# A change to a kernel

A Trainium2 kernel in raw Bass. Each change is traced through the code before it is run; then its result is given, and at the end why.

## The inputs

From the reference program:

~~~python
kernel_name = 'mk_vit_tower_d4_tok_img256_r4_57e772'
~~~

The reference program's inputs, by name, type and shape:

~~~text
x: float32 [128, 64, 64, 3]
L0_tok_input_grid: float32 [64, 64, 2]
L0_tok_P_w: float32 [5, 32]
L0_tok_P_b: float32 [32]
L0_tok_spec_wr: float32 [4, 32, 32, 16, 16]
L0_tok_spec_wi: float32 [4, 32, 32, 16, 16]
L0_tok_conv_w: float32 [4, 32, 32, 3, 3]
L0_tok_conv_b: float32 [4, 32]
L0_tok_Q1_w: float32 [32, 32]
L0_tok_Q1_b: float32 [32]
L0_tok_Q2_w: float32 [32, 1]
L0_tok_Q2_b: float32 [1]
L0_attn_Wq: float32 [64, 64]
L0_attn_bq: float32 [64]
L0_attn_Wk: float32 [64, 64]
L0_attn_bk: float32 [64]
L0_attn_Wv: float32 [64, 64]
L0_attn_bv: float32 [64]
L0_attn_Wl: float32 [64, 64]
L0_attn_bl: float32 [64]
L0_attn_gamma: float32 [64]
L0_attn_beta: float32 [64]
L0_ffn_ln1_w: float32 [64]
L0_ffn_ln2_w: float32 [64]
L0_ffn_wq: float32 [64, 64]
L0_ffn_wk: float32 [32, 64]
L0_ffn_wv: float32 [32, 64]
L0_ffn_wo: float32 [64, 64]
L0_ffn_router_w: float32 [8, 64]
L0_ffn_w1: float32 [8, 170, 64]
L0_ffn_w2: float32 [8, 64, 170]
L0_ffn_w3: float32 [8, 170, 64]
L1_attn_ln1_g: float32 [64]
L1_attn_ln1_b: float32 [64]
L1_attn_qkv_w: float32 [64, 192]
L1_attn_qkv_b: float32 [192]
L1_attn_bias_table: float32 [1023]
L1_attn_scale: float32 []
L1_attn_proj_w: float32 [64, 64]
L1_attn_proj_b: float32 [64]
L1_attn_ln2_g: float32 [64]
L1_attn_ln2_b: float32 [64]
L1_ffn_W1: float32 [64, 256]
L1_ffn_b1: float32 [256]
L1_ffn_Wg: float32 [256, 8]
L1_ffn_bg: float32 [8]
L1_ffn_Wd: float32 [8, 256, 64]
L1_ffn_bd: float32 [8, 64]
L2_attn_ln1_g: float32 [64]
L2_attn_ln1_b: float32 [64]
L2_attn_Wx: float32 [64, 256]
L2_attn_bx: float32 [256]
L2_attn_Wq: float32 [32, 4]
L2_attn_Wk: float32 [32, 4]
L2_attn_Wv: float32 [32, 32]
L2_attn_Wo: float32 [256, 64]
L2_attn_bo: float32 [64]
L2_attn_ln2_g: float32 [64]
L2_attn_ln2_b: float32 [64]
L2_attn_W1: float32 [64, 256]
L2_attn_b1: float32 [256]
L2_attn_W2: float32 [256, 64]
L2_attn_b2: float32 [64]
L2_ffn_sW1: float32 [64, 64]
L2_ffn_sb1: float32 [64]
L2_ffn_sW2: float32 [64, 128]
L2_ffn_sb2: float32 [128]
L2_ffn_sW3: float32 [128, 64]
L2_ffn_sb3: float32 [64]
L2_ffn_eW1: float32 [4, 64, 128]
L2_ffn_eb1: float32 [4, 128]
L2_ffn_eW2: float32 [4, 128, 64]
L2_ffn_eb2: float32 [4, 64]
L2_ffn_eW3: float32 [4, 64, 64]
L2_ffn_eb3: float32 [4, 64]
L2_ffn_gW: float32 [64, 4]
L2_ffn_gb: float32 [4]
L3_attn_Wq: float32 [64, 512]
L3_attn_Wk: float32 [64, 512]
L3_attn_Wv: float32 [64, 512]
L3_attn_Wo: float32 [512, 64]
L3_ffn_Wg: float32 [64, 8]
L3_ffn_bg: float32 [8]
L3_ffn_W1: float32 [8, 64, 128]
L3_ffn_b1: float32 [8, 128]
L3_ffn_W2: float32 [8, 128, 64]
L3_ffn_b2: float32 [8, 64]
~~~

## The kernel

This version passes the check below. Parts that the changes do not touch are left out, as marked.

~~~python
import numpy as np
import concourse.bass as bass
from concourse import mybir
from contextlib import ExitStack
F32 = mybir.dt.float32
ACT = mybir.ActivationFunctionType
ALU = mybir.AluOpType
AX = mybir.AxisListType
IMGS, ROWS, COLS, WID, LAYERS = 128, 64, 64, 32, 4
MX, MY = 16, 16
J = ROWS // 2
PIX = J * COLS
MODES = 2 * MX * MY
CH = 512
PAIRS = IMGS // 2
XT = IMGS * 6 // 128
ET = 2 + XT
# ... lines 18 to 22 left out
def tokenizer_constants():
# ... lines 24 to 26 left out
    fwd = np.zeros((4, 32, 4, 4, 2, 2, 8, 8))
    inv = np.zeros((8, 8, 2, 4, 2, 16, 32))
    for k, (px, py) in enumerate(cls):
        kx, ky = 2 * a + px, 2 * a + py
        row = 2 * (4 * p[None, :, None] + j4[:, None, None]) + s[None, None, :]
        ang = 2 * np.pi * (kx[:, None] * row[:, None, :, :, None, None] / ROWS
                           + ky * w[None, :, None, None, None, None] / COLS)
        fwd[:, :, :, k, :, 0], fwd[:, :, :, k, :, 1] = np.cos(ang), -np.sin(ang)
        c = np.where(ky == 0, 1.0, 2.0)[:, None, None, None] / (ROWS * COLS)
        row = 2 * np.arange(16)[None, :] + s[:, None]
        ang = 2 * np.pi * (kx[:, None, None, None, None] * row[:, :, None] / ROWS
                           + ky[:, None, None, None] * w / COLS)
        inv[:, :, 0, k], inv[:, :, 1, k] = c * np.cos(ang), -c * np.sin(ang)
    sign = np.where(np.arange(128) // 32 % 2 == 0, 1.0, -1.0).reshape(128, 1)
    return (np.ascontiguousarray(fwd.reshape(128, 4, 4, 2, 128), np.float32),
            np.ascontiguousarray(inv.reshape(128, 4, 2, CH), np.float32),
            np.ascontiguousarray(sign, np.float32), np.eye(128, dtype=np.float32))
def build_tokenizer(nc, x_pairs, grid_rows, embed_w, embed_b, spec_uv, conv_w, conv_b, q1_w, q1_b, q2_w, q2_b,
                    fwd_dram, inv_dram, sign_dram, eye_dram, tok, h_dram, g_dram, m_dram):
    with ExitStack() as ctx:
        sb = lambda n, s: ctx.enter_context(nc.sbuf_tensor(n, s, F32))
        pb = lambda n, k: ctx.enter_context(nc.psum_tensor(n, [128, k, CH], F32))
        sem = lambda n: ctx.enter_context(nc.semaphore(n))
        PADDED = PIX + 2 * COLS
        spectra = sb("spectra", [128, IMGS * 128])
        g_img = spectra[:].rearrange("p (n m) -> p n m", n=IMGS)
        rows_flat = sb("rows_in", [128, 2 * PADDED])
# ... lines 54 to 60 stand in the diff
        inverse = work[:, 0:2048].rearrange("p (y g h x) -> p y g h x", y=2, g=4, h=2)
        spectral = work[:, 2048:4096]
        plane_of = [spectra[:, 2304 * t:2304 * t + 2304] if t < 7 else work[:, 0:2304] for t in range(ET)]
        planes = [ap[:, 0:PLANE] for ap in plane_of]
        inner = [ap[:, PITCH + 1:PITCH + 1 + J * PITCH].rearrange("p (j w) -> p j w", w=PITCH)[:, :, 0:COLS]
# ... lines 66 to 74 stand in the diff
        eye = sb("eye", [128, 128])
        sign = sb("sign", [128, 1])
        expand_bd = sb("expand_bd", [128, 64])
        embed_t = sb("embed_t", [128, 32])
        x_conv = sb("x_conv", [128, 64])
        conv_bd = sb("conv_bd", [128, 3, 64])
        conv_t = sb("conv_taps", [128, 3, 3, WID])
        conv_bias = sb("conv_bias", [128, 1])
        q1_t = sb("q1_taps", [128, 32])
        q1_bias = sb("q1_bias", [128, 1])
# ... lines 85 to 95 stand in the diff
        grid_pad = scratch("grid_pad", (2, 3, PLANE))
        x_slots = scratch("x_slots", (IMGS, 4, 3, RUN))
# ... lines 98 to 104 stand in the diff
        expand_in = sem("expansion_loaded")
        late_in = sem("late_constants_loaded")
        zeroed = sem("tiles_zeroed")
        pads_zeroed = sem("pads_zeroed")
        conv_in = sem("conv_weights_loaded")
        q_ready = sem("q_bias_scaled")
        basis_in = sem("basis_loaded")
        tile_in = [sem(f"tile_loaded{t}") for t in range(ET)]
# ... lines 113 to 124 left out
        z_done = sem("z_done")
# ... lines 126 to 128 left out
        a_copied = sem("inverse_copied")
        l1_done = sem("inverse_summed")
        h_new = sem("h_new")
        flip_done = sem("flip_done")
        turned_copied = sem("turned_copied")
        rows_folded = sem("rows_folded")
        cols_folded = sem("cols_folded")
        fwd_done = sem("fwd_done")
        g_ready = sem("g_ready")
        h_stored = [sem(f"h_stored{u}") for u in range(2)]
        g_stored = [sem(f"g_stored{u}") for u in range(2)]
        q1_done = sem("q1_done")
        q1_scaled = sem("q1_scaled")
        q1_leaky = sem("q1_leaky")
# ... lines 143 to 157 stand in the diff
                eng.wait_ge(signal, value)
        def pe_need(pe, signal, value):
            if not (isinstance(value, int) and value <= 0):
                pe.wait_ge(signal, value)
                pe.nop(nofuse=True)
        def sp_need(sp, signal, value):
            need(sp, signal, value)
            sp.wait_ge(zeroed, NZERO)
        def looped(eng, start, end):
            return nc.Fori(start, end, engines=bass.OrderedEngineSet([eng.engine]),
                           hint_back_edge=eng.engine == mybir.EngineType.PE)
        def over_layer(eng, body):
            body(0)
            with looped(eng, 1, NP - 1) as i:
                body(i)
            body(NP - 1)
        def over_head(eng, body):
            body(0)
            body(1)
            with looped(eng, 2, NP - 1) as i:
                body(i)
            body(NP - 1)
        is_first = lambda n: isinstance(n, int) and n == 0
        is_last = lambda n: isinstance(n, int) and n == PAIRS - 1
        tile_s = lambda t: t if t < 2 else (t - 2) // 3
        XSTORES = 16 * (ET // 2)
        x_tiles = x_pairs.rearrange("n (a p) x -> p (n a) x", a=2)
        def sp_embed_loads(sp):
            for t in range(2):
                sp.wait_ge(zeroed, 2 * t + 2)
                sp.dma_start(inner[t][0:2, :, :],
                             grid_rows[2 * t:2 * t + 2, :].rearrange("p (j w) -> p j w", w=COLS)).then_inc(tile_in[t], 16)
            sp.dma_start(eye[:], eye_dram).then_inc(basis_in, 16)
            for t in range(2, ET):
                sp.wait_ge(zeroed, 3 + t)
                sp.dma_start(inner[t], x_tiles[t - 2, :, :].rearrange("p (j w) -> p j w", w=COLS)).then_inc(tile_in[t], 16)
                if t == 2:
                    sp.dma_start(fwd[:], fwd_dram).then_inc(basis_in, 16)
        def sp_store_plane(sp, t):
            sp.wait_ge(tile_in[t], 16)
            sp.wait_ge(zeroed, NZERO)
# ... lines 199 to 202 left out
        def sp_store_spectrum(sp, t):
            sp.wait_ge(g_ready, t + 1)
            sp.wait_ge(zeroed, NZERO)
            if t < 2:
                sp.dma_start(grid_spec[3 * t:3 * t + 3, :, :].rearrange("p r m -> p (r m)"),
                             modes_out[t % 2][0:3, :]).then_inc(g_stored[t % 2], 16)
            else:
                sp.dma_start(x_spec[:, t - 2, :, :].rearrange("g r m -> g (r m)"), modes_out[t % 2][:])\
                    .then_inc(g_stored[t % 2], 16)
        def sp_slot(sp, slot):
            start, rows = ROW_START[slot], ROW_SET[slot]
            sp.wait_ge(pad_stored, 16 * ET)
# ... lines 215 to 218 left out
        def sp_expansion(sp):
            for ri in range(2):
                for s in range(2):
                    cols = slice(32 * ri, 32 * ri + 32)
                    at = 6 * s + ri
                    sp.dma_start(expand_bd[at:at + 5:2, cols], embed_w[2:5, :]).then_inc(expand_in, 16)
                    sp.dma_start(expand_bd[at + 12:at + 15:2, cols], embed_w[0:2, :]).then_inc(expand_in, 16)
                    sp.dma_start(expand_bd[at + 16:at + 17, cols], embed_b.rearrange("(o c) -> o c", o=1)).then_inc(expand_in, 16)
# ... lines 227 to 229 left out
        def sp_late_constants(sp, r):
            column = lambda ap: ap.rearrange("(c o) -> c o", o=1)
            part, at = slice(32 * r, 32 * r + 32), 3 * r
# ... lines 233 to 255 left out
        def sp_grid_modes(sp):
            for u in range(2):
                sp.wait_ge(g_stored[u], 16)
            for g in range(4):
                at = 32 * g + 12
# ... lines 261 to 263 left out
        def sp_embed_stores(sp):
# ... lines 265 to 268 left out
            sp.wait_ge(pad_stored, 16 * ET)
            for u in range(2):
                sp.wait_ge(g_stored[u], XSTORES)
# ... lines 272 to 274 left out
        def sp_grid_rows(sp, u):
            for dx in range(3):
                at = 32 * dx + 12
                sp.dma_start(x_rows[u][at:at + 12, :, 0:SPAN],
                             grid_slots.rearrange("r k x -> (r k) x")[:, dx:dx + SPAN].unsqueeze(1).broadcast_to([12, 2, SPAN])).then_inc(grid_rows_in[u], 16)
        def sp_x_rows(sp, u, n):
            for dx in range(3):
                sp.dma_start(x_rows[u][32 * dx:32 * dx + 12, :, 0:SPAN],
                             x_slots[bass.ds(2 * n, 2), :, :, dx:dx + SPAN].rearrange("a r c x -> (r c) a x"))\
                    .then_inc(x_rows_in[u], 16)
        def sp_h_rows(sp, u, n):
            for h in range(2):
                at = COLS + PIX // 2 * h
                sp.dma_start(rows_in[u][:, at:at + PIX // 2].rearrange("c (p x) -> c p x", p=4),
                             h_in[bass.ds(n, 1), h, :, :, :].rearrange("n c p x -> (n c) p x")).then_inc(rows_loaded[u], 16)
        def sp_conv_weights(sp, l):
            layer = lambda dy: conv_w[bass.ds(l, 1), dy, :, :, :].rearrange("l c x o -> (l c) x o")
            for a in range(2):
                for s in range(2):
                    at = 32 * (2 * a + s)
                    for so in range(2):
                        sp.dma_start(conv_t[at:at + 32, :, so, :], layer(s - so + 1)).then_inc(conv_in, 16)
                    sp.dma_start(conv_t[at:at + 32, :, 2, :], layer(0 if s else 2)).then_inc(conv_in, 16)
            for k in range(4):
                sp.dma_start(conv_bias[32 * k:32 * k + 32, :],
                             conv_b[bass.ds(l, 1), :].rearrange("l (c o) -> (l c) o", o=1)).then_inc(conv_in, 16)
        NCONV = 16
        def sp_store_rows(sp, u, n, layers):
            sp.wait_ge(h_new, 2 * (layers + n) + 2)
            sp.wait_ge(zeroed, NZERO)
            for p in range(4):
# ... lines 306 to 353 stand in the diff
                if a >= 1:
                    sp_store_mixed(sp, l, a - 1)
                if kind == "first" and a >= 4:
                    sp_late_constants(sp, a - 4)
            if kind == "first":
                sp.wait_ge(slots_stored, 16 * 8)
                sp_grid_rows(sp, 0)
                sp_x_rows(sp, 0, 0)
            else:
                for u in range(2):
                    sp_need(sp, h_stored[u], 64 * NP * l)
                sp_need(sp, pads_zeroed, l)
# ... lines 366 to 380 stand in the diff
                    n = 2 * i + u
                    if not is_last(n):
                        sp_need(sp, a_done, 2 * (layers + n))
                        sp_load_modes(sp, 1 - u, n + 1)
                    if not is_first(n) and not is_last(n):
                        sp_need(sp, z_done, layers + n)
                        rows(sp, 1 - u, n + 1)
                    if kind == "last":
# ... lines 389 to 427 stand in the diff
            sp_embed_loads(sp)
            sp.wait_ge(zeroed, NZERO)
            for t in range(ET):
                sp_store_plane(sp, t)
            sp.dma_start(sign[:], sign_dram).then_inc(basis_in, 16)
            sp_expansion(sp)
            sp_load_weights(sp, 0, 0)
# ... lines 435 to 438 left out
            sp_mix(sp, 0, "first")
            sp_layer(sp, 0, "first")
            with sp.Fori(1, LAST) as l:
                sp_mix(sp, l, "mid")
                sp_layer(sp, l, "mid")
            sp_mix(sp, LAST, "last")
            sp_layer(sp, LAST, "last")
# ... lines 446 to 453 stand in the diff
                nc.gpsimd.memset(planes[t], 0.0).then_inc(zeroed, 1)
                pool.wait_ge(zeroed, 2 * t + 1)
                nc.gpsimd.memset(inner[t], 1.0).then_inc(zeroed, 1)
            for t in range(2, ET):
                nc.gpsimd.memset(planes[t], 0.0).then_inc(zeroed, 1)
            nc.gpsimd.memset(expand_bd[:], 0.0).then_inc(zeroed, 1)
            nc.gpsimd.memset(embed_t[:], 0.0).then_inc(zeroed, 1)
            nc.gpsimd.memset(x_conv[:], 0.0).then_inc(zeroed, 1)
            nc.gpsimd.memset(q2_bd[:], 0.0).then_inc(zeroed, 1)
# ... lines 463 to 468 stand in the diff
            if a == 0:
                pe.wait_ge(modes_loaded[u], 32 * (i + NP * l + 1))
                pe.nop(nofuse=True)
            pe_need(pe, a_copied, 2 * n + a)
            for s in range(2):
                for k in range(4):
                    for p in range(4):
                        last = nc.tensor.matmul(ab[32 * p:32 * p + 32, s, 128 * k:128 * k + 128], mode_tile[u][:, k, a, :],
                                                inv[:, k, s, 128 * p:128 * p + 128], start=True, stop=True)
            last.then_inc(a_done, 1)
        def pe_x_conv(pe, u, i, l):
            n = 2 * i + u + PAIRS * l
            pe_need(pe, z_free, 2 * n)
            pe.wait_ge(x_rows_in[u], 48 * (i + 1))
            pe.nop(nofuse=True)
            if isinstance(n, int) and n < 2:
                pe_need(pe, grid_rows_in[u], 48)
            for s in range(2):
                if s == 1:
                    pe.wait_ge(g_ready, ET + n - 1)
                    pe.nop(nofuse=True)
# ... lines 490 to 494 left out
            last.then_inc(z_done, 1)
        def pe_conv(pe, u, i, kind, l):
            n = 2 * i + u + PAIRS * l
            pe_need(pe, z_free, 2 * n)
            pe.wait_ge(rows_loaded[u], 32 * (i + NP * (l - 1) + 1))
            pe.nop(nofuse=True)
            SHIFTED = ((1, slice(0, COLS), slice(0, COLS)), (0, slice(1, COLS), slice(0, COLS - 1)),
                       (2, slice(0, COLS - 1), slice(1, COLS)))
            def moving(part, p, down, cols):
                start = COLS * (1 + down)
                return rows_in[u][part, start:start + PIX].rearrange("c (h q j w) -> c q h j w", h=2, q=4, w=COLS)[:, p, :, :, cols]
            for so in range(2):
                if so == 1 and kind != "last":
                    pe.wait_ge(g_ready, ET + n - 1)
                    pe.nop(nofuse=True)
                for dx, out, src in SHIFTED:
                    for p in range(4):
                        for a in range(2):
                            part = slice(64 * a, 64 * a + 64)
                            nc.tensor.matmul(section(zb[32 * p:32 * p + 32, 2 * a + so, :])[:, :, :, out],
                                             conv_t[part, dx, so, :], moving(part, p, 0, src), start=(dx == 1), stop=False)
            for dx, out, src in SHIFTED:
                for p in range(4):
                    for a in range(2):
                        for s in range(2):
                            part = slice(32 * (2 * a + s), 32 * (2 * a + s) + 32)
                            last = nc.tensor.matmul(section(zb[32 * p:32 * p + 32, 2 * a + 1 - s, :])[:, :, :, out],
# ... lines 522 to 534 stand in the diff
            g = n + before
            pe.wait_ge(turned_copied, 2 * g + q + 1)
            pe.nop(nofuse=True)
            if q == 0:
                pe_need(pe, z_free, 2 * (layers + n) + (2 if is_last(n) else 3))
# ... lines 540 to 551 stand in the diff
            pe.nop(nofuse=True)
            if q == 0:
                pe_need(pe, g_ready, t - 1)
            bank = zb[:, 2 + t % 2, :].rearrange("p (r x a y b) -> p r x a y b", r=2, x=2, a=8, y=2)
            for x in range(2):
                for p in range(4):
                    last = nc.tensor.matmul(bank[:, :, x, :, q, :], turned[q][:, x, p, :], fwd[:, p, 2 * x + q, tile_s(t), :],
                                            start=(q == 0 and x == 0 and p == 0), stop=(q == 1 and x == 1 and p == 3))
            last.then_inc(fwd_done, 1)
        def pe_q1(pe, u, m, r):
            if r == 0:
                pe.wait_ge(h_new, 2 * (PAIRS * LAST + m) + 2)
                pe.nop(nofuse=True)
                pe_need(pe, tok_ready, m)
            pe_need(pe, q1_leaky, 2 * m + r)
            for k in range(4):
                for p in range(2):
                    part = slice(32 * (2 * r + p), 32 * (2 * r + p) + 32)
                    last = nc.tensor.matmul(tb[32 * k:32 * k + 32, p, :], q1_t[part, :], rows_out[u][part, CH * k:CH * k + CH],
                                            start=True, stop=True)
            last.then_inc(q1_done, 1)
        hidden = lambda p: turned[p // 2][:, p % 2, :, :].rearrange("p b n -> p (b n)")
# ... lines 574 to 579 left out
        def pe_pair(pe, u, i, kind, l):
            n = 2 * i + u
            before, layers = ET + PAIRS * l, PAIRS * l
# ... lines 583 to 612 left out
        def pe_last(pe, kind, l):
            before, layers = ET + PAIRS * l, PAIRS * l
# ... lines 615 to 624 left out
        def _(pe):
# ... lines 626 to 631 left out
            def expand(i):
                if i == 0:
                    pe.wait_ge(expand_in, 16 * 15)
                    pe.wait_ge(x_modes_in, 16 * 8)
                    pe.wait_ge(g_ready, ET)
                    pe.wait_ge(turned_copied, 2 * ET)
                elif i >= 2:
                    pe.wait_ge(expand_act, i - 1)
                    pe.wait_ge(expand_dve, i - 1)
                pe.nop(nofuse=True)
                for px in range(2):
                    for g in range(4):
                        rows = slice(32 * g, 32 * g + 24)
                        last = nc.tensor.matmul(xbank[i % 2][g][64 * px:64 * px + 64, :], expand_bd[rows, :],
                                                x_modes[rows, 4 * i:4 * i + 4, 128 * px:128 * px + 128], start=True, stop=True)
                last.then_inc(expanded, 1)
            def mix(l, first):
                if first:
                    for i in range(8):
                        expand(i)
                    pe.wait_ge(expand_act, 8)
                    pe.wait_ge(expand_dve, 8)
                else:
                    pe_need(pe, z_free, 2 * PAIRS * l)
# ... lines 656 to 673 stand in the diff
                pe.nop(nofuse=True)
                pe.wait_ge(mixed_dve, 8 * (l + 1))
                pe.nop(nofuse=True)
                pe.wait_ge(conv_in, 64 + 16 * NCONV * l)
                pe.nop(nofuse=True)
            pe.wait_ge(basis_in, 32)
# ... lines 680 to 689 stand in the diff
            pe.nop(nofuse=True)
            for dx in range(3):
                last = nc.tensor.matmul(ab[32 * dx:32 * dx + 32, 0, 0:64], embed_t[:], conv_bd[:, dx, :],
                                        start=True, stop=True)
            last.then_inc(x_conv_done, 1)
            pe_need(pe, x_conv_ready, 1)
            run("first", 0)
            with pe.Fori(1, LAST) as l:
# ... lines 698 to 700 left out
            mix(LAST, False)
            mix_out(LAST)
            run("last", LAST)
        @block.scalar
        def _(act):
# ... lines 706 to 721 stand in the diff
                nc.scalar.activation(by_row[:, r, :].rearrange("p (b n) -> p b n", b=2), tb[:], ACT.Identity,
# ... lines 723 to 731 stand in the diff
                def next_inverse(a):
                    if not is_last(n):
                        inverse_copy(n + 1 + layers, a)
                if is_first(n):
                    inverse_copy(n + layers, 0)
                    inverse_copy(n + layers, 1)
                if kind == "last":
                    if not (isinstance(n, int) and n < 2):
# ... lines 740 to 747 left out
                g = n - 1 + ET + layers
# ... lines 749 to 756 left out
            def run(kind, l):
# ... lines 758 to 761 left out
                if kind != "last":
                    for q in range(2):
                        turned_copy(PAIRS - 1 + ET + PAIRS * l, q)
                    modes_copy(1, PAIRS - 1, l, NP - 1)
                else:
                    tokens(0, PAIRS - 2, NP - 1)
                    scaled(PAIRS - 1, 0)
                    scaled(PAIRS - 1, 1)
                    tokens(1, PAIRS - 1, NP - 1)
            def mix(l, first):
                if first:
                    for i in range(8):
                        act.wait_ge(expanded, i + 1)
                        for g in range(2):
                            at = 128 * (32 * g + 4 * i)
                            last = nc.scalar.activation(spectra[:, at:at + CH], xbank[i % 2][g], ACT.Identity)
# ... lines 778 to 786 stand in the diff
                    act.wait_ge(x_conv_done, 1)
                    nc.scalar.activation(x_conv[0:96, :], ab[0:96, 0, 0:64], ACT.Identity).then_inc(x_conv_ready, 1)
                run(kind, l)
            for t in range(ET):
                for q in range(2):
# ... lines 792 to 798 stand in the diff
            act.wait_ge(q_ready, 1)
            layer(LAST, "last")
        @block.vector
        def _(dve):
            def inverse_sums(n, a):
                dve.wait_ge(a_copied, 2 * n + a + 1)
                need(dve, spec_ready, 2 * n)
                up, low = (inv_copy[a][:, :, 256 * x:256 * x + 256].rearrange("p s (y m) -> p s y m", y=2) for x in range(2))
# ... lines 807 to 809 left out
            def spectral_rows(n):
                dve.wait_ge(l1_done, 2 * n + 2)
                need(dve, z_free, 2 * n)
                base, delta = (inverse[:, y, :, :, :].rearrange("p g h (j w) -> p (g h j) w", w=COLS // 2) for y in range(2))
                halves = spectral.rearrange("p (r v w) -> p r v w", v=2, w=COLS // 2)
                nc.vector.tensor_tensor(halves[:, :, 0, :], base, delta, ALU.add).then_inc(spec_ready, 1)
                nc.vector.tensor_tensor(halves[:, :, 1, :], base, delta, ALU.subtract).then_inc(spec_ready, 1)
            def new_rows(u, n, kind, l, i):
                g = n + PAIRS * l
                need(dve, h_stored[u], 64 * (NP * l + i) if kind != "last" else 64 * NP * LAST)
                if kind != "last":
                    dve.wait_ge(rows_folded, ET + g - 1)
# ... lines 822 to 824 left out
                dve.wait_ge(z_done, g + 1)
# ... lines 826 to 840 left out
            def fold_cols(g):
                dve.wait_ge(rows_folded, g + 1)
                v = by_row[:].rearrange("p x (j v w) -> p (x j) v w", v=2, w=COLS // 2)
                for y, op in ((0, ALU.add), (1, ALU.subtract)):
                    need(dve, flip_done, 2 * g + y - 1)
                    nc.vector.tensor_tensor(folded[:, y, :, :, :].rearrange("p x b (j w) -> p (x b j) w", w=COLS // 2),
                                            v[:, :, 0, :], v[:, :, 1, :], op).then_inc(cols_folded, 1)
            def fold_tile(t):
                dve.wait_ge(tile_in[t], 16)
                dve.wait_ge(zeroed, ET + 2)
# ... lines 851 to 853 left out
            def fold_pair(u, n, layers):
                dve.wait_ge(h_new, 2 * (layers + n) + 2)
# ... lines 856 to 858 left out
            def pair(u, i, kind, l):
                n, layers = 2 * i + u, PAIRS * l
                def next_inverse(a):
                    if not is_last(n):
                        inverse_sums(n + 1 + layers, a)
                if is_first(n):
                    inverse_sums(n + layers, 0)
                    inverse_sums(n + layers, 1)
                    spectral_rows(n + layers)
                new_rows(u, n, kind, l, i)
                next_inverse(0)
                if kind == "last":
# ... lines 871 to 873 left out
                    if not is_last(n):
                        spectral_rows(n + 1 + layers)
# ... lines 876 to 878 left out
                fold_pair(u, n, layers)
                next_inverse(1)
                fold_cols(ET + layers + n)
                if not is_last(n):
                    spectral_rows(n + 1 + layers)
            def head(m, r):
# ... lines 885 to 891 stand in the diff
                def body(i):
                    for u in range(2):
                        pair(u, i, kind, l)
                (over_head if kind == "last" else over_layer)(dve, body)
# ... lines 896 to 901 stand in the diff
                        dve.wait_ge(expanded, i + 1)
                        for g in range(2, 4):
                            at = 128 * (32 * g + 4 * i)
                            last = nc.vector.tensor_copy(spectra[:, at:at + CH], xbank[i % 2][g])
                        last.then_inc(expand_dve, 1)
                else:
                    need(dve, z_done, PAIRS * l)
                    for u in range(2):
                        nc.vector.memset(rows_in[u][:, 0:COLS], 0.0)
                        last = nc.vector.memset(rows_in[u][:, COLS + PIX:PADDED], 0.0)
# ... lines 912 to 926 stand in the diff
            dve.wait_ge(basis_in, 48)
            mix(0, True)
            dve.wait_ge(late_in, 16 * NLATE)
            dve.wait_ge(conv_in, 64)
            nc.vector.tensor_scalar(q1_bias01[:], q1_bias[:], 0.01, None, ALU.mult).then_inc(q_ready, 1)
            run("first", 0)
            with dve.Fori(1, LAST) as l:
# ... lines 934 to 936 left out
            mix(LAST, False)
            dve.wait_ge(conv_in, 64 + 16 * NCONV * LAST)
            run("last", LAST)
# ... lines 940 to 948 left out
def block_constants():
# ... lines 950 to 957 left out
    sign = np.where(np.arange(hd) < hd // 2, -1.0, 1.0)
# ... lines 959 to 964 left out
    c["before"] = np.tile((e[None, :] < e[:, None]).astype(np.float32).reshape(1, 64), (128, 1))
# ... lines 966 to 1093 left out
def packed(parts):
    total = sum(np.asarray(v).shape[1] for v in parts.values())
    out, at, where = np.zeros((128, total), np.float32), 0, {}
# ... lines 1097 to 1163 left out
    def sem(self, stage, who):
        return self.sems[stage, who]
# ... lines 1166 to 1171 left out
    def need(self, who, step, u):
        self.eng.wait_ge(self.s.sem(self.stage, who), self.s.count(self.stage, who, step, u, self.it))
        if self.apart:
            self.eng.nop(nofuse=True)
# ... lines 1176 to 1182 left out
def build_blocks(nc, tok, out_dram, weights_dram, consts_dram, where_w, where_c):
    with ExitStack() as ctx:
        sb = lambda n, s: ctx.enter_context(nc.sbuf_tensor(n, s, F32))
        sem = lambda n: ctx.enter_context(nc.semaphore(n))
        wts = sb("weights", [128, weights_dram.shape[1]])
        cst = sb("constants", [128, consts_dram.shape[1]])
        def W(name):
            src, where = (wts, where_w) if name in where_w else (cst, where_c)
            p, at, n = where[name]
# ... lines 1192 to 1219 left out
        eye = W("eye")
# ... lines 1221 to 1233 left out
        def moments_vector(d, tag, src, first=None):
            for u in R:
                if first:
                    first(u)
                else:
                    d.eng.wait_ge(sig.sem(d.before, "dve"), sig.count(d.before, "dve", "h", u, d.it))
# ... lines 1240 to 1257 left out
        def ln_vector(d, tag, src, dst, first=None, out=None):
# ... lines 1259 to 1324 left out
        at = lambda t: 128 * (2 * (t % 2) + t // 2)
# ... lines 1326 to 1360 left out
        def rank_vector(d, score, n, k, before, after, to=None):
# ... lines 1362 to 1855 left out
        def small_softmax(d, src, n, after, exp_step, at=96, who="pe", by_half=lambda ap: ap):
# ... lines 1857 to 1875 left out
        def small_exp(a, n, step, at=96):
# ... lines 1877 to 2536 left out
        first = where_w["l0a_beta"][1] + where_w["l0a_beta"][2]
# ... lines 2538 to 2540 left out
        def _(sp):
            sp.dma_start(cst[:], consts_dram).then_inc(loaded, 16)
            sp.dma_start(wts[:, 0:first], weights_dram[:, 0:first]).then_inc(loaded, 16)
# ... lines 2544 to 2548 left out
            sp.dma_start(wts[:, first:], weights_dram[:, first:]).then_inc(rest, 16)
# ... lines 2550 to 2639 left out
def kernel(**inputs):
# ... lines 2641 to 2650 left out
    scratch = lambda name, shape: nc.dram_tensor(name, shape, F32, kind="Internal").ap()
# ... lines 2652 to 2661 left out
~~~

## The check

Each version is built for the chip and then run in the instruction-level simulator with its race detector on. The run must end, and the outputs must be finite and agree with the reference within bounds. A version can fail by a data race, a semaphore race, a deadlock, NaN or inf, wrong values, a read of memory that it has not written, or a refusal by the build. The simulator fills memory that was never written with NaN and refuses most reads of bytes that still belong to an earlier tile. The race detector takes semaphore waits and drains, with what follows from them, as order. Queue order serves between TensorE's matmuls and transposes, except in the row-tile case below; on another engine it does not order a compute instruction's write after an earlier compute instruction's read, whatever the distance. It also counts as data races, when nothing orders them, two engines on one PSUM bank and 32-partition quadrant, reads included; two matmuls from different row tiles of one tiling mode into one bank and quadrant; and two Pool instructions in which different Q7 cores both read or both write the same 16 partitions, the cores being counted from each operand's start partition. A wait on an engine's compute instruction covers its earlier compute instructions. Most reads of SBUF or PSUM bytes last written under another tensor's name are refused, padding included.

## Change 1, to the kernel above

~~~diff
--- before.py
+++ after.py
@@ -54,7 +54,7 @@
         rows_in = [rows_flat[:, PADDED * u:PADDED * u + PADDED] for u in range(2)]
         rows_flat_out = sb("rows_out", [128, 2 * PIX + 4160])
         rows_out = [rows_flat_out[:, PIX * u:PIX * u + PIX] for u in range(2)]
-        mixed = [rows_flat_out[:, 4096 + 2048 * v:4096 + 2048 * v + 2048] for v in range(2)]
+        mixed = [rows_flat_out[:, at:at + 2048] for at in (4096, 6144, 0, 2048)]
         x_modes = rows_flat_out[:, 0:8192].rearrange("p (n m) -> p n m", m=MX * MY)
         x_rows = [ap.rearrange("p (a n) -> p a n", a=2) for ap in (rows_flat[:, 0:4160], rows_flat_out[:, 4096:8256])]
         work = sb("work", [128, 4096])
@@ -66,9 +66,11 @@
                  for ap in plane_of]
         by_row = sb("by_row", [128, 2, 1024])
         folded = sb("folded", [128, 2, 2, 4, 128])
-        inv_copy = [sb("inv_copy", [128, 2, CH])[:], spectra[:, 15360:16384].rearrange("p (s x) -> p s x", s=2)]
-        turned = [sb(f"turned{q}", [128, 2, 4, 128]) for q in range(2)]
-        modes_out = [sb(f"modes_out{u}", [128, MODES]) for u in range(2)]
+        turned_both = sb("turned", [128, 2, 2, 4, 128])
+        inv_copy = [sb(f"inv_copy{a}", [128, 2, CH]) for a in range(2)]
+        turned = [turned_both[:, q, :, :, :] for q in range(2)]
+        modes_out = [inv_copy[0][:, u, :] for u in range(2)]
+        tok_out = [spectra[:, CH * u:CH * u + CH] for u in range(2)]
         mode_tile = [sb(f"mode_tile{u}", [128, 4, 2, WID]) for u in range(2)]
         fwd = sb("fwd_basis", [128, 4, 4, 2, 128])
         inv = sb("inv_basis", [128, 4, 2, CH])
@@ -85,11 +87,13 @@
         q1_bias01 = sb("q1_bias01", [128, 1])
         q2_bd = sb("q2_bd", [128, 4])
         q2_bias = sb("q2_bias", [128, 1])
-        uv = [sb(f"uv{u}", [128, 2, MY, WID]) for u in range(2)]
+        uv_flat = [sb("uv", [128, 2048])[:], by_row[:].rearrange("p x n -> p (x n)"),
+                   folded[:].rearrange("p y x b n -> p (y x b n)"), turned_both[:].rearrange("p q x b n -> p (q x b n)")]
+        uv = [ap.rearrange("p (x r y o) -> p x r y o", x=2, r=2, y=MY) for ap in uv_flat]
         zb, ab, tb = pb("zbank", 4), pb("abank", 2), pb("tbank", 2)
         gb = zb[:, 3, :]
-        mix_lo = [zb[:, 0:2, :], ab[:, 0:2, :]]
-        mix_hi = [zb[:, 2:4, :], tb[:, 0:2, :]]
+        mix_bank = [[zb[:, y, :] for y in range(4)], [ab[:, 0, :], ab[:, 1, :], tb[:, 0, :], tb[:, 1, :]]]
+        mix_half = [[zb[:, 0:2, :], zb[:, 2:4, :]], [ab[:, 0:2, :], tb[:, 0:2, :]]]
         xbank = [[zb[:, g, :] for g in range(4)], [ab[:, 0, :], ab[:, 1, :], tb[:, 0, :], tb[:, 1, :]]]
         scratch = lambda name, shape: nc.dram_tensor(name, shape, F32, kind="Internal").ap()
         x_pad = scratch("x_pad", (IMGS, 2, 3, PLANE))
@@ -98,7 +102,6 @@
         grid_slots = scratch("grid_slots", (4, 3, RUN))
         x_spec = scratch("x_spec", (IMGS, 6, 2, MX * MY))
         grid_spec = scratch("grid_spec", (6, 2, MX * MY))
-        g_half = scratch("g_half", (2 * WID, 2, IMGS, 128))
         m_img = scratch("m_img", (IMGS, 4, 8, CH))
         h_sec = h_dram.rearrange("n a s c (p x) -> n p c (a s) x", p=4)
         h_in = h_dram.rearrange("n a s c (p h x) -> n h (a s c) p x", p=4, h=2)
@@ -143,15 +146,14 @@
         q2_done = sem("q2_done")
         tok_ready = sem("tok_ready")
         tok_stored = [sem(f"tok_stored{u}") for u in range(2)]
-        g_in = sem("spectra_loaded")
-        uv_in = [sem(f"uv_loaded{u}") for u in range(2)]
+        uv_in = [sem(f"uv_loaded{v}") for v in range(4)]
         uv_ready = sem("uv_signed")
         mix_done = sem("mix_done")
         mixed_act = sem("mixed_copied_act")
         mixed_dve = sem("mixed_copied_dve")
-        m_stored = [sem(f"m_stored{u}") for u in range(2)]
+        m_stored = [sem(f"m_stored{v}") for v in range(4)]
         NP = PAIRS // 2
-        NZERO = ET + 2 + 7
+        NZERO = ET + 2 + 8
         LAST = LAYERS - 1
         def need(eng, signal, value):
             if not (isinstance(value, int) and value <= 0):
@@ -306,48 +308,47 @@
                 sp.dma_start(h_sec[bass.ds(n, 1), p, :, :, :].rearrange("n c g x -> (n c) g x"),
                              rows_out[u][32 * p:32 * p + 32, :].rearrange("c (g x) -> c g x", g=4))\
                     .then_inc(h_stored[u], 16)
-        def sp_store_modes(sp, u, n, before):
-            sp.wait_ge(g_ready, before + n + 1)
-            sp.wait_ge(zeroed, NZERO)
-            for a in range(2):
-                sp.dma_start(g_half[:, :, bass.ds(2 * n + a, 1), :].rearrange("p r a m -> p r (a m)"),
-                             modes_out[u][64 * a:64 * a + 64, 0:256].rearrange("p (r m) -> p r m", r=2))\
-                    .then_inc(g_stored[u], 16)
         def sp_store_tokens(sp, u, n):
             sp.wait_ge(tok_ready, n + 1)
             sp.wait_ge(zeroed, NZERO)
             for k in range(4):
                 for h in range(2):
                     sp.dma_start(tok[bass.ds(2 * n + k // 2, 1), k % 2, 16 * h:16 * h + 16, :].rearrange("g (p j) w -> (g p) j w", p=4),
-                                 modes_out[u][k:k + 97:32, 256 * h:256 * h + 256].rearrange("p (j w) -> p j w", w=COLS))\
+                                 tok_out[u][k:k + 97:32, 256 * h:256 * h + 256].rearrange("p (j w) -> p j w", w=COLS))\
                         .then_inc(tok_stored[u], 16)
         def sp_load_modes(sp, u, n):
             for a in range(2):
                 sp.dma_start(mode_tile[u][:, :, a, :],
                              m_img[bass.ds(2 * n + a, 1), :, :, :].rearrange("n k b (m o) -> (n b m) k o", o=WID))\
                     .then_inc(modes_loaded[u], 16)
-        def sp_load_spectra(sp, imgs):
-            for part in range(4):
-                px, ri = part // 2, part % 2
-                sp.dma_start(g_img[32 * part:32 * part + 32, imgs, :].rearrange("p n m -> p (n m)"),
-                             g_half[32 * px:32 * px + 32, ri, imgs, :].rearrange("c n m -> c (n m)")).then_inc(g_in, 16)
-        EARLY = slice(0, 116)
-        LATE = (slice(116, 120), slice(120, IMGS))
         def sp_load_weights(sp, l, a):
-            v = a % 2
-            sp_need(sp, mix_done, 8 * l + a - 1)
+            v = a % 4
+            if a >= 4:
+                sp.wait_ge(mix_done, 8 * l + a - 3)
+                sp.wait_ge(zeroed, NZERO)
+            elif a == 0:
+                sp_need(sp, mix_done, 8 * l)
+            elif a == 1:
+                sp.wait_ge(cols_folded, 2 * (ET + PAIRS * l))
+                sp.wait_ge(zeroed, NZERO)
+            elif a == 2:
+                sp.wait_ge(flip_done, 2 * (ET + PAIRS * l))
+                sp.wait_ge(zeroed, NZERO)
+            else:
+                sp.wait_ge(fwd_done, 2 * (ET + PAIRS * l))
+                sp.wait_ge(zeroed, NZERO)
             for px in range(2):
-                sp.dma_start(uv[v][64 * px:64 * px + 64, :, :, :].rearrange("p a y o -> p (a y o)"),
+                sp.dma_start(uv[v][64 * px:64 * px + 64, px, :, :, :].rearrange("p r y o -> p (r y o)"),
                              spec_uv[bass.ds(l, 1), 8 * px + a, :, :].rearrange("l p n -> (l p) n")).then_inc(uv_in[v], 16)
         def sp_store_mixed(sp, l, a):
             sp.wait_ge(mixed_act, 8 * l + a + 1)
             sp.wait_ge(zeroed, NZERO)
             sp.wait_ge(mixed_dve, 8 * l + a + 1)
             sp.wait_ge(zeroed, NZERO)
-            sp.dma_start(m_img[:, :, a, :], mixed[a % 2].rearrange("p (k x) -> p k x", k=4)).then_inc(m_stored[a % 2], 16)
+            sp.dma_start(m_img[:, :, a, :], mixed[a % 4].rearrange("p (k x) -> p k x", k=4)).then_inc(m_stored[a % 4], 16)
         def sp_mix(sp, l, kind):
             for a in range(8):
-                if a >= 2 or (a == 1 and kind == "first"):
+                if a >= 4 or (a >= 1 and kind == "first"):
                     sp_load_weights(sp, l, a)
                 if kind == "first" and a in (1, 2, 3, 4):
                     sp_slot(sp, a - 1)
@@ -366,15 +367,15 @@
                 sp_h_rows(sp, 0, 0)
                 sp_h_rows(sp, 1, 1)
             sp_store_mixed(sp, l, 7)
-            for u in range(2):
-                sp.wait_ge(m_stored[u], 16 * 4 * (l + 1))
+            for v in range(4):
+                sp.wait_ge(m_stored[v], 16 * 2 * (l + 1))
                 sp.wait_ge(zeroed, NZERO)
             sp_load_modes(sp, 0, 0)
             if kind == "first":
                 sp_grid_rows(sp, 1)
                 sp_x_rows(sp, 1, 1)
         def sp_layer(sp, l, kind):
-            before, layers = ET + PAIRS * l, PAIRS * l
+            layers = PAIRS * l
             rows = sp_x_rows if kind == "first" else sp_h_rows
             def body(i):
                 for u in range(2):
@@ -389,39 +390,20 @@
                         if not (isinstance(n, int) and n < 3):
                             sp_store_tokens(sp, 1 - u, n - 3)
                         continue
-                    if not (isinstance(n, int) and n < 2):
-                        sp_store_modes(sp, u, n - 2, before)
                     if not is_first(n):
                         sp_store_rows(sp, 1 - u, n - 1, layers)
-                    if isinstance(n, int) and n == PAIRS - 2 and kind != "first":
-                        for w in range(2):
-                            sp.wait_ge(g_stored[w], XSTORES + 32 * (NP * l + 29))
-                            sp.wait_ge(zeroed, NZERO)
-                        sp_load_spectra(sp, EARLY)
+                    if isinstance(n, int) and n == PAIRS - 2:
                         sp_load_weights(sp, l + 1, 0)
-                        sp_load_weights(sp, l + 1, 1)
             (over_head if kind == "last" else over_layer)(sp, body)
             if kind == "last":
                 for n in range(PAIRS - 3, PAIRS):
                     sp_store_tokens(sp, n % 2, n)
                 return
-            if kind == "first":
-                sp_need(sp, z_done, PAIRS)
-                sp_load_spectra(sp, EARLY)
-                sp_load_weights(sp, l + 1, 0)
-                sp_load_weights(sp, l + 1, 1)
-            sp_store_modes(sp, 0, PAIRS - 2, before)
-            for w in range(2):
-                sp.wait_ge(g_stored[w], XSTORES + 32 * (NP * l + 31))
-                sp.wait_ge(zeroed, NZERO)
-            sp_load_spectra(sp, LATE[0])
             sp_store_rows(sp, 1, PAIRS - 1, layers)
             sp_conv_weights(sp, l + 1)
-            sp_store_modes(sp, 1, PAIRS - 1, before)
-            for w in range(2):
-                sp.wait_ge(g_stored[w], XSTORES + 32 * NP * (l + 1))
-                sp.wait_ge(zeroed, NZERO)
-            sp_load_spectra(sp, LATE[1])
+            for a in range(1, 4):
+                sp_load_weights(sp, l + 1, a)
+        mixed_of = lambda a, py: mixed[a % 4].rearrange("p (x b y n) -> p b y x n", x=2, b=2, y=8)[:, py, :, :, :]
         block = ctx.enter_context(nc.Block())
         @block.sync
         def _(sp):
@@ -446,8 +428,9 @@
             for u in range(2):
                 sp.wait_ge(tok_stored[u], 128 * NP)
                 sp.wait_ge(h_stored[u], 64 * NP * LAST)
-                sp.wait_ge(g_stored[u], XSTORES + 32 * NP * LAST)
-                sp.wait_ge(m_stored[u], 16 * 4 * LAYERS)
+                sp.wait_ge(g_stored[u], XSTORES)
+            for v in range(4):
+                sp.wait_ge(m_stored[v], 16 * 2 * LAYERS)
         @block.gpsimd
         def _(pool):
             for t in range(2):
@@ -463,6 +446,7 @@
             nc.gpsimd.memset(conv_bd[:], 0.0).then_inc(zeroed, 1)
             nc.gpsimd.memset(rows_flat[:], 0.0).then_inc(zeroed, 1)
             nc.gpsimd.memset(rows_flat_out[:], 0.0).then_inc(zeroed, 1)
+            nc.gpsimd.memset(uv_flat[0], 0.0).then_inc(zeroed, 1)
         section = lambda ap: ap.rearrange("c (h j w) -> c h j w", h=2, w=COLS)
         def pe_inverse(pe, u, i, l, a):
             n = 2 * i + u + PAIRS * l
@@ -522,13 +506,15 @@
                                                     conv_t[part, dx, 2, :], moving(part, p, -1 if s else 1, src),
                                                     start=False, stop=(dx == 2))
             last.then_inc(z_done, 1)
-        def pe_flip(pe, g, q):
+        def pe_flip(pe, g, q, tile=False):
             pe.wait_ge(cols_folded, 2 * g + q + 1)
             pe.nop(nofuse=True)
             pe_need(pe, turned_copied, 2 * g + q)
             for x in range(2):
                 for b in range(4):
-                    last = nc.tensor.transpose(tb[:, x, 128 * b:128 * b + 128], folded[:, q, x, b, :], eye[:])
+                    out = tb[:, x, 128 * b:128 * b + 128] if tile else \
+                        tb[:, x, :].rearrange("n (s p a c) -> n s p a c", s=2, p=4, a=2)[:, b % 2, :, b // 2, :]
+                    last = nc.tensor.transpose(out, folded[:, q, x, b, :], eye[:])
             last.then_inc(flip_done, 1)
         by_mode = lambda ap: ap.rearrange("p (r a y b) -> p r a y b", r=2, a=8, y=2)
         def pe_forward(pe, n, before, layers, q):
@@ -540,12 +526,10 @@
             for p in range(4):
                 for s in range(2):
                     for x in range(2):
-                        for a in range(2):
-                            at = 32 * (2 * a + x)
-                            last = nc.tensor.matmul(by_mode(gb[at:at + 32, 0:256])[:, :, :, q, :],
-                                                    turned[q][:, x, 2 * a + s, 32 * p:32 * p + 32],
-                                                    fwd[:, p, 2 * x + q, s, :], start=(q == 0 and p == 0 and s == 0),
-                                                    stop=(q == 1 and p == 3 and s == 1))
+                        last = nc.tensor.matmul(by_mode(gb[64 * x:64 * x + 64, 0:256])[:, :, :, q, :],
+                                                turned[q].rearrange("n x b m -> n x (b m)")[:, x, 64 * (4 * s + p):64 * (4 * s + p) + 64],
+                                                fwd[:, p, 2 * x + q, s, :], start=(q == 0 and p == 0 and s == 0),
+                                                stop=(q == 1 and p == 3 and s == 1))
             last.then_inc(fwd_done, 1)
         def pe_tile_forward(pe, t, q):
             pe.wait_ge(turned_copied, 2 * t + q + 1)
@@ -656,18 +640,15 @@
                     pe_need(pe, g_ready, ET + PAIRS * l)
                     pe_need(pe, a_copied, 2 * PAIRS * l)
                     pe_need(pe, turned_copied, 2 * (ET + PAIRS * l))
-                    pe_need(pe, g_in, 192 * l)
                 for a in range(8):
                     pe.wait_ge(uv_ready, 8 * l + a + 1)
                     pe.nop(nofuse=True)
                     pe_need(pe, mixed_act, 8 * l + a - 1)
                     pe_need(pe, mixed_dve, 8 * l + a - 1)
                     for y in range(MY):
-                        for px in range(2):
-                            part = slice(64 * px, 64 * px + 64)
-                            bank = (mix_hi if px else mix_lo)[a % 2][:, y // 8, :]
-                            last = nc.tensor.matmul(bank[:, 64 * (y % 8):64 * (y % 8) + 64].rearrange("p (r o) -> p r o", r=2),
-                                                    g_img[part, :, 16 * a + y], uv[a % 2][part, :, y, :], start=True, stop=True)
+                        out = mix_bank[a % 2][y // 4][:, 128 * (y % 4):128 * (y % 4) + 128]
+                        last = nc.tensor.matmul(out.rearrange("p (x r o) -> p x r o", x=2, r=2),
+                                                g_img[:, :, 16 * a + y], uv[a % 4][:, :, :, y, :], start=True, stop=True)
                     last.then_inc(mix_done, 1)
             def mix_out(l):
                 pe.wait_ge(mixed_act, 8 * (l + 1))
@@ -680,10 +661,10 @@
             for t in range(ET + 1):
                 if t >= 1:
                     pe_tile_forward(pe, t - 1, 0)
-                    pe_flip(pe, t - 1, 1)
+                    pe_flip(pe, t - 1, 1, True)
                     pe_tile_forward(pe, t - 1, 1)
                 if t < ET:
-                    pe_flip(pe, t, 0)
+                    pe_flip(pe, t, 0, True)
             mix(0, True)
             mix_out(0)
             pe.wait_ge(late_in, 16 * NLATE)
@@ -706,16 +687,24 @@
             def inverse_copy(n, a):
                 act.wait_ge(a_done, 2 * n + a + 1)
                 need(act, l1_done, 2 * n + a - 1)
-                nc.scalar.activation(inv_copy[a], ab[:], ACT.Identity).then_inc(a_copied, 1)
+                nc.scalar.activation(inv_copy[a][:], ab[:], ACT.Identity).then_inc(a_copied, 1)
             def turned_copy(g, q):
                 act.wait_ge(flip_done, 2 * g + q + 1)
                 need(act, fwd_done, 2 * g + q - 1)
-                nc.scalar.activation(turned[q][:].rearrange("p x b n -> p x (b n)"), tb[:], ACT.Identity)\
+                nc.scalar.activation(turned[q].rearrange("p x b n -> p x (b n)"), tb[:], ACT.Identity)\
                     .then_inc(turned_copied, 1)
             def modes_copy(u, n, l, i):
                 act.wait_ge(fwd_done, 2 * (ET + PAIRS * l + n) + 2)
-                act.wait_ge(g_stored[u], XSTORES + 32 * (NP * l + i))
-                nc.scalar.activation(modes_out[u][:, 0:256], gb[:, 0:256], ACT.Identity).then_inc(g_ready, 1)
+                act.nop(nofuse=True)
+                for x in range(2):
+                    for a in range(2):
+                        at = 64 * x + 32 * a
+                        for r in range(2):
+                            part = slice(64 * x + 32 * r, 64 * x + 32 * r + 32)
+                            image = g_img[part, 2 * n + a, :] if isinstance(n, int) else \
+                                g_img[part, bass.ds(2 * n + a, 1), :].rearrange("p n m -> p (n m)")
+                            last = nc.scalar.activation(image, gb[at:at + 32, 128 * r:128 * r + 128], ACT.Identity)
+                last.then_inc(g_ready, 1)
             def scaled(m, r):
                 act.wait_ge(q1_done, 2 * m + r + 1)
                 need(act, q1_leaky, 2 * m + r - 1)
@@ -723,9 +712,8 @@
                                      bias=q1_bias01[:], scale=0.01).then_inc(q1_scaled, 1)
             def tokens(u, m, i):
                 act.wait_ge(q2_done, m + 1)
-                act.wait_ge(g_stored[u], XSTORES + 32 * NP * LAST)
                 need(act, tok_stored[u], 128 * i)
-                nc.scalar.activation(modes_out[u][:], tb[:, 0, :], ACT.Identity, bias=q2_bias[:]).then_inc(tok_ready, 1)
+                nc.scalar.activation(tok_out[u], tb[:, 0, :], ACT.Identity, bias=q2_bias[:]).then_inc(tok_ready, 1)
             def pair(u, i, kind, l):
                 n, layers = 2 * i + u, PAIRS * l
                 late = not is_first(n)
@@ -778,9 +766,9 @@
                         last.then_inc(expand_act, 1)
                 for a in range(8):
                     act.wait_ge(mix_done, 8 * l + a + 1)
-                    need(act, m_stored[a % 2], 16 * (4 * l + a // 2))
-                    nc.scalar.activation(mixed[a % 2][:, 0:1024].rearrange("p (b n) -> p b n", b=2), mix_lo[a % 2], ACT.Identity)\
-                        .then_inc(mixed_act, 1)
+                    need(act, m_stored[a % 4], 16 * (2 * l + a // 4))
+                    nc.scalar.activation(mixed_of(a, 0), mix_half[a % 2][0].rearrange("p b (y x n) -> p (b y) x n", y=4, x=2),
+                                         ACT.Identity).then_inc(mixed_act, 1)
             def layer(l, kind):
                 mix(l, kind == "first")
                 if kind == "first":
@@ -792,7 +780,7 @@
                     turned_copy(t, q)
                 act.wait_ge(fwd_done, 2 * t + 2)
                 need(act, g_stored[t % 2], 16 * (t // 2))
-                nc.scalar.activation(modes_out[t % 2][:], zb[:, 2 + t % 2, :], ACT.Identity).then_inc(g_ready, 1)
+                nc.scalar.activation(modes_out[t % 2], zb[:, 2 + t % 2, :], ACT.Identity).then_inc(g_ready, 1)
             layer(0, "first")
             with act.Fori(1, LAST) as l:
                 layer(l, "mid")
@@ -885,7 +873,7 @@
                 dve.wait_ge(q1_scaled, 2 * m + r + 1)
                 if r == 0:
                     need(dve, q2_done, m)
-                nc.vector.scalar_tensor_tensor(out=turned[r][:].rearrange("p x b n -> p x (b n)"), in0=tb[:],
+                nc.vector.scalar_tensor_tensor(out=turned[r].rearrange("p x b n -> p x (b n)"), in0=tb[:],
                                                scalar=q1_bias[:], in1=by_row[:, r, :].rearrange("p (b n) -> p b n", b=2),
                                                op0=ALU.add, op1=ALU.max).then_inc(q1_leaky, 1)
             def run(kind, l):
@@ -896,6 +884,9 @@
                 if kind == "last":
                     for r in range(2):
                         head(PAIRS - 1, r)
+            def clear(v):
+                for x in range(2):
+                    nc.vector.memset(uv_flat[v][64 * x:64 * x + 64, 1024 * (1 - x):1024 * (1 - x) + 1024], 0.0)
             def mix(l, first):
                 if first:
                     for i in range(8):
@@ -912,15 +903,23 @@
                     last.then_inc(pads_zeroed, 1)
                 for a in range(9):
                     if a < 8:
-                        v = a % 2
-                        dve.wait_ge(uv_in[v], 32 * (4 * l + a // 2 + 1))
-                        flat = uv[v][:, 0, :, :].rearrange("p y o -> p (y o)")
+                        v = a % 4
+                        if a == 1:
+                            clear(v)
+                        elif a == 2:
+                            dve.wait_ge(flip_done, 2 * (ET + PAIRS * l))
+                            clear(v)
+                        elif a == 3:
+                            dve.wait_ge(fwd_done, 2 * (ET + PAIRS * l))
+                            clear(v)
+                        dve.wait_ge(uv_in[v], 32 * (2 * l + a // 4 + 1))
+                        flat = uv[v][:, :, 0, :, :].rearrange("p x y o -> p x (y o)")
                         nc.vector.tensor_scalar(flat, flat, sign[:], None, ALU.mult).then_inc(uv_ready, 1)
                     if a >= 1:
                         m = a - 1
                         dve.wait_ge(mix_done, 8 * l + m + 1)
-                        need(dve, m_stored[m % 2], 16 * (4 * l + m // 2))
-                        nc.vector.tensor_copy(mixed[m % 2][:, 1024:2048].rearrange("p (b n) -> p b n", b=2), mix_hi[m % 2])\
+                        need(dve, m_stored[m % 4], 16 * (2 * l + m // 4))
+                        nc.vector.tensor_copy(mixed_of(m, 1), mix_half[m % 2][1].rearrange("p b (y x n) -> p (b y) x n", y=4, x=2))\
                             .then_inc(mixed_dve, 1)
             for t in range(ET):
                 fold_tile(t)
~~~

### Trace

1. The diff in order:
   - `mixed` goes from two 2048-column buffers to four: columns 4096, 6144, 0 and 2048 of `rows_flat_out`.
   - `turned` becomes one tensor, `inv_copy` two tensors; `modes_out` lies in `inv_copy[0]`, `tok_out` in `spectra`.
   - `uv` becomes four block-diagonal buffers: a new tensor, `by_row`, `folded`, `turned_both`.
   - `mix_bank`/`mix_half` replace `mix_lo`/`mix_hi`. `g_half` and `g_in` go; `uv_in` and `m_stored` become four each; `NZERO` grows by one.
   - `sp_store_modes` and `sp_load_spectra` go; `sp_load_weights` gets new waits and is issued at new places.
   - A Pool memset of `uv_flat[0]` is added.
   - `pe_flip` permutes its output columns; `pe_forward` uses 64-row outputs; the mix matmul uses K=128.
   - ACT `modes_copy` writes `g_img`; `tokens` loses a wait; the ACT and DVE mix copies are reindexed; DVE gains `clear(v)`.

2. Space. `uv` was two tensors of 1024 words and is now one of 2048. `modes_out` gave up 1024 words and the second `inv_copy` takes 1024. `turned` is unchanged. No growth, so no sum is needed.

3. Block-diagonal mix. `uv[v][64*px:..., px]` is the diagonal. `clear` zeroes flat columns `1024*(1-x)` of half x, exactly the off-diagonal. `uv[0]` is zeroed by Pool; 8 memsets follow the ET+2 plane ones, matching `NZERO = ET+2+8` (`expand_bd`, `embed_t`, `x_conv`, `q2_bd`, `conv_bd`, `rows_flat`, `rows_flat_out`, `uv_flat[0]`). The sign multiply leaves zeros as zeros. At a=4..7 only the diagonal is reloaded, so the zeros persist. Each matmul writes 128 columns of a bank with `start=True`; nothing accumulates across y. Closed.

4. PSUM in the mix. a=0 uses zb 0..3, a=1 uses ab and tb. ACT reads `mix_half[..][0]`, DVE `[1]`, on different banks. PE at a=2 needs `mixed_act` and `mixed_dve` at 8l+1, so a=0 was read. Closed.

5. Spectra layout. With s=b%2, a=b//2 the flip puts image a, class s, p at columns 256s+64p+32a; slice `64*(4*s+p)` takes both images for (s,p). Output rows are 64x+32a+c. `modes_copy` sends gb partitions 64x+32a, half r, to partitions 64x+32r, image 2n+a: starts are multiples of 32 and the widths are 32. The `uv` DMA puts px at 64px, which agrees. Does ACT overwrite spectra that the mix still reads? It waits `fwd_done`, whose matmuls follow the mix in PE order. Closed.

6. `m_stored` counts. Buffer v is stored twice per layer. ACT at a waits 16*(2l+a//4): a=2, l=1 gives 32, which says only that both layer-0 uses of mixed[2] as a mix output were stored. The SP end wait 32(l+1) matches.

7. Who else uses columns 0:4096? `rows_out[0]` is columns 0:2048 and `rows_out[1]` 2048:4096 (PIX=32*64=2048). So mixed[2] is `rows_out[0]` and mixed[3] is `rows_out[1]`. In layer 0 `sp_store_rows(sp, u, n, layers)` issues four DMAs reading `rows_out[u]`, completing on `h_stored[u]`. Question: does anything hold the layer-1 write of mixed[2] until the store of n=62 has finished reading?
   - ACT at a=2, l=1: `act.wait_ge(mix_done, 11)` and `need(act, m_stored[2], 32)`; no `h_stored`.
   - `mix_done` 11 needs `uv_ready` 11, hence `uv_in[2]`, hence the SP load. SP waits `cols_folded`, `flip_done`, `fwd_done` there. It comes after `sp_store_rows` was issued, but issue is not completion: the Trainium skill's DMA page says completion is not FIFO per issuing engine and only the completion semaphore shows it.
   - DVE `new_rows` at n=62 waits `h_stored[0]` 64*31, covering stores to n=60 only; n=62's store needs 64*32.
   - SP `sp_mix` waits `h_stored[u], 64*NP*l`, but after the loop over a, where `sp_store_mixed` for a=0..6 has already waited for the copies of those blocks, a=2 included. PE's mix has no such wait.

   The old mixed buffers were columns 4096:8192, apart from `rows_out`, so that late wait sufficed there. Now ACT and DVE write bytes that the h stores of n=62 (a=2) and n=63 (a=3) may still read. Nothing orders them: an unordered DMA read against engine writes.

8. `clear(1)` at layer 1. DVE's last reads of `by_row` are in `fold_cols(ET+63)`. Then `mix` waits `z_done` 64, which precedes that pair's fold, and `uv_in[0]`, whose load SP issues at n=62 with only `mix_done` waited. `if a == 1: clear(v)` has no wait of its own, while a=2 and a=3 wait `flip_done` and `fwd_done`. SP's `cols_folded` wait reaches DVE only through `uv_in[1]`, waited for after the clear. The memset writes `by_row[0:64, 1024:2048]` of the flat view after same-engine reads, and DVE queue order does not order a write after an earlier read in this check. Elsewhere the code waits for this (`new_rows` waits `rows_folded`). A second unordered pair. In layer 0 the `expanded` wait reaches `turned_copied` 2*ET, hence every `cols_folded`, so that trip is ordered.

9. Remaining places. `modes_out` in `inv_copy[0]`: tile stores end before `inverse_copy`, since `a_done` needs `modes_loaded`, issued after `sp_embed_stores`-type waits on `g_stored`; the exact lines are partly left out. `tok_out` overwrites spectra only after the last mix, through `q2_done`. Loads of `uv[2]` and `uv[3]` wait for PE's last use by `flip_done` and `fwd_done`. No illegal operand shows.

10. Forecast. Layer 0 should run; at the layer 1 mix the `by_row` clear comes first and then the mixed[2] and mixed[3] writes against the h stores. Both are unordered by construction, whatever the timing, and both are data races on SBUF. No build refusal or wrong index was found ahead of them.

Verdict before the run: it fails with a data race (chance of passing: 6 in 100).

### Result

The version failed with a data race.

~~~text
RaceCondition: Single-core race (core 0)
READ(by_row) without proper synchronization with prior op WRITE(by_row) which is DVE instruction #50, but this READ is only synchronized with DVE instructions through #44.
Prior Instruction I-7752 : DVE Memset out=[dt.float32@by_row_set+1024:[[2048, 64], [1, 1024]]] mode=Const constant=0 
Current Instruction I-7755 : DVE TensorScalarPtr wait:S[uv_loaded1]>=32 out=[dt.float32@by_row_set:[[2048, 128], [1024, 2], [1, 512]]] in=[dt.float32@by_row_set:[[2048, 128], [1024, 2], [1, 512]], dt.float32@sign_set:[[1, 128], [1, 1]]] op0=AluOpType.mult reverse0=False op1=AluOpType.bypass reverse1=False apply_transpose=False is_tensor_scalar_addr=False is_scalar_tensor_tensor=False is_tensor_tensor_scan=False negate_second_output=False  update:S[uv_signed]++1
~~~

## Trying a fix

The READ is instruction I-7755, the sign multiply in place on `by_row`, which is `uv_flat[1]`. The WRITE is I-7752, DVE #50, the memset of the first 64 partitions at column 1024: the x=0 half of `clear(1)`. The wait `uv_loaded1` >= 32 is layer 0, a=1. It proves that the weights arrived; SP's load never waits for the clear, so DVE is known only through #44. The change's `clear(v)` signals nothing, so a=2 and a=3 have the same gap. A repair can signal each clear and make DVE wait before the multiply. One count per clear gives `3 * l + a`. Steps 7 and 8 name two later faults also mended: `clear(1)` gets a wait for `cols_folded`, and reuse of `rows_out` one for `h_stored`, waited for in SP's loads, upstream of both copies.

~~~diff
--- before.py
+++ after.py
@@ -149,4 +149,5 @@
         uv_in = [sem(f"uv_loaded{v}") for v in range(4)]
         uv_ready = sem("uv_signed")
+        uv_cleared = sem("uv_cleared")
         mix_done = sem("mix_done")
         mixed_act = sem("mixed_copied_act")
@@ -338,4 +339,6 @@
                 sp.wait_ge(fwd_done, 2 * (ET + PAIRS * l))
                 sp.wait_ge(zeroed, NZERO)
+            if a in (2, 3):
+                sp_need(sp, h_stored[a - 2], 64 * NP * l)
             for px in range(2):
                 sp.dma_start(uv[v][64 * px:64 * px + 64, px, :, :, :].rearrange("p r y o -> p (r y o)"),
@@ -887,5 +890,6 @@
             def clear(v):
                 for x in range(2):
-                    nc.vector.memset(uv_flat[v][64 * x:64 * x + 64, 1024 * (1 - x):1024 * (1 - x) + 1024], 0.0)
+                    last = nc.vector.memset(uv_flat[v][64 * x:64 * x + 64, 1024 * (1 - x):1024 * (1 - x) + 1024], 0.0)
+                last.then_inc(uv_cleared, 1)
             def mix(l, first):
                 if first:
@@ -906,4 +910,5 @@
                         v = a % 4
                         if a == 1:
+                            dve.wait_ge(cols_folded, 2 * (ET + PAIRS * l))
                             clear(v)
                         elif a == 2:
@@ -913,4 +918,6 @@
                             dve.wait_ge(fwd_done, 2 * (ET + PAIRS * l))
                             clear(v)
+                        if a in (1, 2, 3):
+                            dve.wait_ge(uv_cleared, 3 * l + a)
                         dve.wait_ge(uv_in[v], 32 * (2 * l + a // 4 + 1))
                         flat = uv[v][:, :, 0, :, :].rearrange("p x y o -> p x (y o)")
~~~

Each clear adds one and three run per layer, so `3 * l + a` names the clear just issued and covers both memsets. The `h_stored` waits count 32 stores of 64 per layer; SP has issued all of them before it loads buffers 2 and 3, so no cycle arises. The `cols_folded` count is already issued by DVE. One more semaphore is used. The main risk is another fault in the large change, hidden behind this early stop or resting on left-out lines. Chance of passing: 80 in 100.

The patched version passed the check.

The pass confirms that waiting on the clear's own increment cures the reported pair. It does not test apart the `cols_folded` and `h_stored` waits; the first try calls both pairs "later faults", which no run shows. Nor was the patched version run on a chip. The overlap of the loads into buffers 2 and 3 with unfinished h stores is given up. No further printed place needs mending.

## Why change 1 failed

Program order on DVE does not order a read after a write; a drain, or a wait that covers the writer, must stand between them; here and in the check none did. Such a wait counts an increment of the writer or of a later DVE compute instruction, or follows from one that does. Before the change no memset wrote these tiles: DMA filled them, and the `uv_in` wait covered all that the multiply read.

On a chip, the Trainium skill's Vector page says the DRAIN does not make a same-engine read-after-write safe and measured a stale tail of about 32 bf16 columns. Here a DMA wait stands between, and stale leftovers would be written back as nonzero off-diagonal weights; whether that happens is not run.

The trace in hindsight. The outcome was forecast rightly, by a wrong cause: the trace named the `by_row` clear against the fold's reads, and the `rows_out` stores, not the clear against the multiply. Step 3 is false at "Closed": a zero times the sign is still zero, but the multiply also reads the cleared bytes, and nothing orders that read after the memset. Step 10 is false at "Layer 0 should run": the wait's count is `32 * (2 * l + a // 4 + 1)` at l=0, a=1. Step 8's pair is ordered by the `cols_folded` wait of the patched version, and step 7's by its `h_stored` waits, but no printed run reached either pair without them. So step 10's "both are data races on SBUF" is not borne out. For step 7, "Nothing orders them" is too strong: within one ring the later weight load's write comes after the store's read, and here both run over all 16 engines, so the load's full `uv_in` count, which both copies follow, covers the store's reads. Step 9 leaned on left-out lines.

To carry over. When a change adds a write, such as a memset, on VectorE in front of another VectorE instruction that reads overlapping bytes, check that a drain or a wait that covers the write stands between them. A wait on a DMA covers it only if the DMA was itself issued after such a wait.
